# A change to a kernel

A Trainium2 kernel in raw Bass. Each change is traced through the code before it is run; then its result is given, and at the end why.

## The inputs

From the reference program:

~~~python
kernel_name = 'mk_early_fusion_embed_d2_tok_img512_r4_c29094'
~~~

The reference program's inputs, by name, type and shape:

~~~text
x: float32 [32, 3, 224, 224]
x_txt: int32 [32, 77]
L0_tok_conv_w: float32 [768, 128]
L0_tok_conv_b: float32 [128]
L0_tok_cls_token: float32 [1, 1, 128]
L0_tok_pos_embed: float32 [1, 197, 128]
L0_tok_ln1_w: float32 [4, 128]
L0_tok_ln1_b: float32 [4, 128]
L0_tok_qkv_w: float32 [4, 128, 384]
L0_tok_qkv_b: float32 [4, 384]
L0_tok_proj_w: float32 [4, 128, 128]
L0_tok_proj_b: float32 [4, 128]
L0_tok_ln2_w: float32 [4, 128]
L0_tok_ln2_b: float32 [4, 128]
L0_tok_fc1_w: float32 [4, 128, 256]
L0_tok_fc1_b: float32 [4, 256]
L0_tok_fc2_w: float32 [4, 256, 128]
L0_tok_fc2_b: float32 [4, 128]
L0_tok_norm_w: float32 [128]
L0_tok_norm_b: float32 [128]
L0_txt_word2sememe: float32 [8000, 512]
L0_txt_W: float32 [512, 128]
L0_attn_w_qkv: float32 [384, 128]
L0_attn_w_agg: float32 [128, 128]
L0_attn_b_agg: float32 [128]
L0_ffn_ln_in_g: float32 [128]
L0_ffn_ln_in_b: float32 [128]
L0_ffn_router_w: float32 [128, 16]
L0_ffn_router_b: float32 [16]
L0_ffn_ew1: float32 [16, 128, 512]
L0_ffn_eb1: float32 [16, 512]
L0_ffn_ew2: float32 [16, 512, 128]
L0_ffn_eb2: float32 [16, 128]
L0_ffn_sw1: float32 [128, 256]
L0_ffn_sb1: float32 [256]
L0_ffn_sw2: float32 [256, 128]
L0_ffn_sb2: float32 [128]
L0_ffn_ff_ln_g: float32 [128]
L0_ffn_ff_ln_b: float32 [128]
L0_ffn_ff_w1: float32 [128, 512]
L0_ffn_ff_b1: float32 [512]
L0_ffn_ff_w2: float32 [512, 128]
L0_ffn_ff_b2: float32 [128]
L1_attn_W_qkv: float32 [128, 384]
L1_attn_b_qkv: float32 [384]
L1_attn_W_out: float32 [128, 128]
L1_attn_b_out: float32 [128]
L1_attn_W_gate: float32 [128, 128]
L1_attn_b_gate: float32 [128]
L1_attn_pos_bias: float32 [43, 8]
L1_attn_scale_embed: float32 [43, 16]
L1_attn_if_gain: float32 [8]
L1_attn_disp_amp: float32 [8]
L1_ffn_Wg: float32 [128, 8]
L1_ffn_W1: float32 [8, 128, 256]
L1_ffn_b1: float32 [8, 256]
L1_ffn_W2: float32 [8, 256, 128]
L1_ffn_b2: float32 [8, 128]
~~~

## The kernel

This version passes the check below. Parts that the changes do not touch are left out, as marked.

~~~python
import math
from contextlib import ExitStack
import concourse.bass as bass
from concourse import mybir
F32 = mybir.dt.float32
BF16 = mybir.dt.bfloat16
I32 = mybir.dt.int32
ACT = mybir.ActivationFunctionType
ALU = mybir.AluOpType
AX = mybir.AxisListType
P = 128
BATCH = 32
HEADS, HD = 8, 16
SLOT = 32
EPS = 1e-5
RSQRT_MAGIC = float(0x5F3759DF)
class Semaphores:
    FIRST = 110
    def __init__(self, nc, ctx):
        self.nc, self.ctx, self.next = nc, ctx, self.FIRST
    def take(self, name):
        self.next += 1
        return self.ctx.enter_context(self.nc.semaphore(name, num=self.next - 1))
    def finish(self):
        self.nc.all_engine_barrier(sems_to_clear=range(self.FIRST, self.next))
class Geometry:
    def __init__(self, tokens):
        self.tokens = tokens
        self.tiles = -(-tokens // P)
        self.start = [t * P for t in range(self.tiles - 1)] + [tokens - P]
        self.own = [0] * (self.tiles - 1) + [P - (tokens - (self.tiles - 1) * P)]
def rsqrt(e, linked, v, y, s):
    linked(e.tensor_scalar(y.bitcast(I32), v.bitcast(I32), -0.5, RSQRT_MAGIC, ALU.mult, ALU.add))
    for _ in range(3):
        linked(e.tensor_tensor(s, y, y, ALU.mult))
        linked(e.scalar_tensor_tensor(s, s, -0.5, v, ALU.mult, ALU.mult))
        linked(e.scalar_tensor_tensor(y, s, 1.5, y, ALU.add, ALU.mult))
def chain(e, sig):
    count = [0]
    def linked(ins):
        count[0] += 1
# ... lines 42 to 48 stand in the diff
    N = layers * rounds
    mlp = "fc1" in w
    wide = nt * T <= 512
    jobs = [(h, list(range(nt))) for h in range(HEADS)] if wide else \
        [(h, [t]) for h in range(HEADS) for t in range(nt)]
    Jb = len(jobs)
    J = G * Jb
    JW = (nt if wide else 1) * T
    QUAD = len(jobs) // 2
    PV_LAG = 3
    SLOTS = 10 if wide else 20
    FIRST_S = 18 if wide else 26
    FC_GAP = 4 if mlp else 0
    PER = J + FC_GAP
    FIRST_ST = PER + (4 if wide else 14)
    LAST_STATS = FIRST_ST + J + PV_LAG + 10
    assert not mlp or 2 * PER + 14 > LAST_STATS
    def order_of():
        tick = {}
        def put(at, *ev):
            tick.setdefault(at, []).append(ev)
        for k in range(N):
            r = k * PER
            for g in range(G):
# ... lines 73 to 84 left out
                for j in range(g * Jb, (g + 1) * Jb):
                    put(r + FIRST_ST + j, "st", k, g, j)
                    if j % QUAD == QUAD - 1:
                        put(r + FIRST_ST + j + PV_LAG, "pv", k, g, j)
                end = r + FIRST_ST + (g + 1) * Jb + PV_LAG
                put(end - 1, "os", k, g, 0)
                put(end + 2, "o", k, g, 0)
                put(end + 5, "oT", k, g, 0)
                put(end + 8, "proj", k, g, 0)
                if mlp:
                    c = r + LAST_STATS
                    put(end + 10, "statsC", k, g, 0)
                    put(c + 4 + 3 * g, "z2", k, g, 0)
# ... lines 98 to 104 stand in the diff
            order += tick[t]
        return order
    order = order_of()
    two = 1 if wide else 2
    NGB = 3 if wide else 2
    needs = {"yT": 1, "qk": two, "v": 1, "m": 1, "o": two, "oT": 1, "proj": 1, "y2T": 1, "fc1": 1, "fc2": 1}
    use, uses = {}, 0
    for ev, k, g, _ in order:
        for i in range(needs.get(ev, 0)):
            use[ev, k, g, i] = (uses % NGB, uses // NGB)
# ... lines 115 to 117 left out
    with ExitStack() as ctx:
        sems = Semaphores(nc, ctx)
        def sb(name, shape, dt=F32):
            return ctx.enter_context(nc.sbuf_tensor(f"{tag}_{name}", shape, dt))
        def signal(name):
            return sems.take(f"{tag}_{name}")
        LW = min(layers, 2)
        Wqk = sb("Wqk", [P, LW, 2 * P])
        Wv = sb("Wv", [P, LW, P])
        bvm = sb("bvm", [P, LW, nt, P])
# ... lines 128 to 149 left out
        OS = sb("OS", [P, 2, T])
        RD = sb("RD", [P, 8 * nt])
        ON = sb("ON", [P, G, nt, P])
        OT = sb("OT", [P, G, nt, P])
        if mlp:
# ... lines 155 to 166 stand in the diff
        scr = nc.dram_tensor(f"{tag}_scr", (G, 2, 3, P, T), BF16).ap()
        gready = [signal(f"gready{i}") for i in range(NGB)]
        gfree = [signal(f"gfree{i}") for i in range(NGB)]
        z_ready = signal("z_ready")
# ... lines 171 to 191 left out
        h2_biased = signal("h2_biased")
        hid_ready = signal("hid_ready")
        rs_ready = signal("rs_ready")
        own = signal("own")
# ... lines 196 to 201 stand in the diff
                     (bvm[:, to, :, :], w["bvm"][l]), (colsA[:, to, :], w["cols"][l]),
                     (rowp[:, to, :], w["rows"][l:l + 1, 0, :].to_broadcast([P, P])), (Wp[:, to, :], w["proj"][l])]
            if mlp:
                loads += [(W1[:, to, :], w["fc1"][l]), (W2[:, to, :, :], w["fc2"][l].rearrange("(c a) b -> a c b", a=P)),
                          (rowf[:, to, :], w["rows"][l:l + 1, 1, :].to_broadcast([P, P]))]
            return loads
        NW = len(weight_loads(0))
        def weights_of(e, k, g):
            if k % rounds == 0 and g == 0:
                l = k // rounds
                e.wait_ge(weights_in[l % LW], 16 * NW * (l // LW + 1))
        def image(k, g):
            return H[:, k % rounds * G + g, :, :]
        def bank_of(e, key):
            b, n = use[key]
            if n > 0:
                e.wait_ge(gfree[b], n)
            return GB[b], gready[b]
        def filled(e, key):
            b, n = use[key]
            e.wait_ge(gready[b], n + 1)
            return GB[b], gfree[b]
        with nc.Block(no_gpsimd_drain=True) as block:
# ... lines 225 to 230 stand in the diff
                for ev, k, g, j in order:
                    l = k // rounds
                    u = k * G + g
                    if ev == "yT" and g == 0 and k % rounds == 4 and 2 <= l + 1 < layers:
                        b, n = use["fc2", l * rounds - 1, G - 1, 0]
                        e.wait_ge(gfree[b], n + 1)
# ... lines 237 to 242 stand in the diff
                            e.wait_ge(stacked[g], 96 * k)
                        e.dma_start(scr[g].rearrange("x p c t -> c x p t"), parts[:, g, :, :, :]).then_inc(spilled[g], 16)
                    if ev == "stack":
                        e.wait_ge(spilled[g], 16 * (k + 1))
# ... lines 247 to 253 left out
                                            scr[g, x, part:part + n, :, :]
                                            .rearrange("p (d h) t -> (p d) h t", h=HEADS)).then_inc(stacked[g], 16)
                    if ev == "m":
                        e.wait_ge(mT_ready, u + 1)
# ... lines 258 to 263 stand in the diff
                    lw, q, u = k // rounds % LW, k % 2, k * G + g
                    if ev in ("yT", "y2T"):
                        if ev == "yT":
                            weights_of(e, k, g)
# ... lines 268 to 272 left out
                        bank, done = bank_of(e, (ev, k, g, 0))
                        for t in range(nt):
                            mm = e.transpose(bank[:, geo.start[t]:geo.start[t] + P], z[:, t, :], ident[:, :])
                        mm.then_inc(done, 1)
                    if ev == "qk":
                        e.wait_ge(yT_ready, u + 1)
                        for x in range(2):
                            if x < two:
                                bank, done = bank_of(e, (ev, k, g, x))
# ... lines 282 to 284 left out
                            if x == 1 or not wide:
                                mm.then_inc(done, 1)
                    if ev == "v":
                        bank, done = bank_of(e, (ev, k, g, 0))
# ... lines 289 to 291 left out
                        mm.then_inc(done, 1)
# ... lines 293 to 316 left out
                    if ev == "m":
                        e.wait_ge(mp_ready, u + 1)
                        bank, done = bank_of(e, (ev, k, g, 0))
# ... lines 320 to 323 left out
                        mm.then_inc(done, 1)
# ... lines 325 to 339 left out
                    if ev == "o":
                        e.wait_ge(os_ready, u + 1)
                        for x in range(2):
                            if x < two:
                                bank, done = bank_of(e, (ev, k, g, x))
# ... lines 345 to 348 left out
                            if x == 1 or not wide:
                                mm.then_inc(done, 1)
                        e.wait_ge(done, use[ev, k, g, two - 1][1] + 1)
                        e.sem_inc(o_turned, 1)
                    if ev == "oT":
                        e.wait_ge(on_ready, u + 1)
                        bank, done = bank_of(e, (ev, k, g, 0))
                        for t in range(nt):
                            mm = e.transpose(bank[:, t * P:(t + 1) * P], ON[:, g, t, :], ident[:, :])
                        mm.then_inc(done, 1)
                    if ev == "proj":
                        e.wait_ge(oT_ready, u + 1)
                        bank, done = bank_of(e, (ev, k, g, 0))
# ... lines 362 to 364 left out
                        mm.then_inc(done, 1)
                    if ev == "fc1":
                        e.wait_ge(y2T_ready, u + 1)
                        bank, done = bank_of(e, (ev, k, g, 0))
# ... lines 369 to 371 left out
                        mm.then_inc(done, 1)
                    if ev == "fc2":
                        e.wait_ge(hid_ready, u + 1)
                        bank, done = bank_of(e, (ev, k, g, 0))
# ... lines 376 to 380 left out
                        mm.then_inc(done, 1)
            @block.scalar
            def _(e):
                def turned(k, g, ev, dst, wcol, bcol, ready):
                    bank, free = filled(e, (ev, k, g, 0))
                    cols = colsA[:, k // rounds % LW, :]
                    e.activation(dst, bank[:, 0:T], ACT.Identity, scale=cols[:, wcol:wcol + 1],
                                 bias=cols[:, bcol:bcol + 1]).then_inc(ready, 1)
                    e.wait_ge(ready, k * G + g + 1)
                    e.sem_inc(free, 1)
                e.wait_ge(prepared, 1)
                for ev, k, g, j in order:
                    lw, u = k // rounds % LW, k * G + g
                    if ev == "z":
                        e.wait_ge(rs_ready, k + 1)
# ... lines 396 to 401 stand in the diff
                    if ev == "y2T":
                        turned(k, g, ev, y2T[:, g, :], 4, 5, y2T_ready)
                    if ev == "qk":
                        if k > 0:
                            e.wait_ge(split2, 2 * (u - G + 1))
                        for x in range(2):
# ... lines 408 to 410 left out
                            a = e.activation(qk32[:, g, x, :], bank[:, at:at + T], ACT.Identity,
                                             bias=colsA[:, lw, x:x + 1])
# ... lines 413 to 415 left out
                        e.wait_ge(gfree[b], n + 1)
# ... lines 417 to 436 left out
                    if ev == "oT":
                        bank, free = filled(e, (ev, k, g, 0))
                        e.activation(OT[:, g, :, :].rearrange("p t c -> p (t c)"), bank[:, 0:nt * P],
                                     ACT.Identity).then_inc(oT_ready, 1)
                        e.wait_ge(oT_ready, u + 1)
                        e.sem_inc(free, 1)
                    if ev == "fc1":
                        bank, free = filled(e, (ev, k, g, 0))
                        for x in range(2):
                            a = e.activation(hid[:, g, x, :], bank[:, x * T:(x + 1) * T], ACT.Gelu,
                                             bias=colsA[:, lw, 6 + x:7 + x])
                        a.then_inc(free, 1)
                        b, n = use[ev, k, g, 0]
                        e.wait_ge(gfree[b], n + 1)
# ... lines 451 to 454 left out
            def _(e):
                for ev, k, g, j in order:
                    lw, u = k // rounds % LW, k * G + g
                    if ev == "qk":
                        weights_of(e, k, g)
                        e.wait_ge(qk_ready, u + 1)
                        if k > 0:
                            e.wait_ge(spilled[g], 16 * k)
                        for x in range(2):
                            e.tensor_copy(parts[:, g, x, 2 * x, :], qk32[:, g, x, :]).then_inc(split1, 1)
                        for x in range(2):
                            e.wait_ge(split1, 2 * u + 1 + x)
                            e.tensor_tensor(rest[:, g, x, :], qk32[:, g, x, :], parts[:, g, x, 2 * x, :],
                                            ALU.subtract).then_inc(split2, 1)
                        e.wait_ge(split2, 2 * u + 2)
                        e.tensor_copy(parts[:, g, :, 1, :], rest[:, g, :, :]).then_inc(split3, 1)
                        e.wait_ge(split3, u + 1)
# ... lines 472 to 477 stand in the diff
                    if ev == "y2T":
                        e.wait_ge(z2_ready, u + 1)
                        e.tensor_tensor(image(k, g), image(k, g), rowf[:, lw:lw + 1, :].to_broadcast([P, nt, P]),
                                        ALU.add).then_inc(h2_biased, 1)
            @block.vector
            def _(e):
                linked, links = chain(e, own)
                A, C = 0, G * nt
                def statistics(h, at, half):
                    for t in range(nt):
                        ins = e.bn_stats(st6[:, half * nt + t, :], h[:, t, :])
                    linked(ins)
                    for t in range(nt):
                        ins = e.bn_aggr(mv[:, at + t, :], st6[:, half * nt + t, :])
                    linked(ins)
# ... lines 493 to 499 stand in the diff
                                            mask[:, t:t + 1].unsqueeze(2).to_broadcast([P, G, HEADS]))
                ins.then_inc(prepared, 1)
                for ev, k, g, j in order:
# ... lines 503 to 513 stand in the diff
                            linked(e.tensor_scalar(var[:, n0:n1], mv[:, n0:n1, 1], EPS, None, ALU.add))
                            rsqrt(e, linked, var[:, n0:n1], rs[:, n0:n1], tmp[:, n0:n1])
                            e.scalar_tensor_tensor(nm[:, n0:n1], mv[:, n0:n1, 0], -1.0, rs[:, n0:n1],
                                                   ALU.mult, ALU.mult).then_inc(rs_ready, 1)
                    if ev == "z2":
                        if k > 0:
                            e.wait_ge(y2T_ready, u - G + 1)
                        for t in range(nt):
                            at = (G + g) * nt + t
                            ins = e.tensor_scalar(Z2[:, g, t, :], image(k, g)[:, t, :], mv[:, at, 0:1],
# ... lines 524 to 537 left out
                    if ev == "s":
# ... lines 539 to 544 left out
                        if j % Jb == Jb - 1:
# ... lines 546 to 549 left out
                            e.tensor_tensor(Mp[:, g, :, 2, :], Mr[:, g, :, :], Mp[:, g, :, 1, :],
                                            ALU.subtract).then_inc(mp_ready, 1)
# ... lines 552 to 563 left out
                    if ev == "o":
# ... lines 565 to 571 left out
                        for x in range(0 if wide else 2):
# ... lines 573 to 576 left out
                            e.tensor_tensor(
                                ON[:, g, :, x * 64:(x + 1) * 64].rearrange("p t (h d) -> p t h d", d=HD),
                                o4[:, :, :, 0:HD], rd.unsqueeze(3).to_broadcast([P, nt, 4, HD]),
                                ALU.mult).then_inc(free, 1)
                        b, n = use[ev, k, g, two - 1]
                        e.wait_ge(gfree[b], n + 1)
                        e.sem_inc(on_ready, 1)
                    if ev == "proj":
# ... lines 585 to 590 left out
                        e.wait_ge(gfree[b], n + 1)
                    if ev == "fc2":
                        e.wait_ge(h2_biased, u + 1)
                        bank, free = filled(e, (ev, k, g, 0))
                        e.tensor_tensor(image(k, g), bank[:, 0:nt * P].rearrange("p (t c) -> p t c", c=P),
                                        image(k, g), ALU.add).then_inc(free, 1)
        sems.finish()
def moe_phase(nc, tag, src, dst, cfg, w, ident):
    E, chunks, act, inner = cfg["experts"], cfg["chunks"], cfg["act"], cfg["inner"]
    S, F = cfg.get("shared", 0), cfg.get("ff_chunks", 0)
    HW = chunks * P
# ... lines 602 to 604 left out
    tokens = src.shape[0]
# ... lines 606 to 613 left out
    SG, GT, SC = 8, 4, 2
    NSG, NG = -(-NTI // SG), -(-NTI // GT)
    NSC = -(-NSG // SC)
    ZR, XR, YR, WR_, HR, RING, YGR, YTR = 3, 6, 4, 5, 2, 16, 3, 4
# ... lines 618 to 621 left out
    with ExitStack() as ctx:
        sems = Semaphores(nc, ctx)
        def sb(name, shape, dt=F32):
            return ctx.enter_context(nc.sbuf_tensor(f"{tag}_{name}", shape, dt))
        def signal(name):
            return sems.take(f"{tag}_{name}")
# ... lines 628 to 648 left out
        before = sb("before", [P, P])
# ... lines 650 to 667 left out
        moved = sb("moved", [P, SG, 2])
# ... lines 669 to 671 left out
        st6 = sb("st6", [P, SC * SG, 6])
        mv = sb("mv", [P, SC * SG, 2])
        var = sb("var", [P, SC * SG])
        rs = sb("rs", [P, SC * SG])
        tmp = sb("tmp", [P, SC * SG])
# ... lines 677 to 714 left out
        TB, GB, HB, YB = banks[0:2], banks[2:4], banks[4:6], banks[6:8]
        zs = nc.dram_tensor(f"{tag}_zs", (ROWS, P), F32).ap()
        ys = nc.dram_tensor(f"{tag}_ys", (NT * SW, P), F32).ap()
        x_in = [signal(f"x_in{i}") for i in range(NSC)]
# ... lines 719 to 721 left out
        own = signal("own")
# ... lines 723 to 763 left out
        out_ready = signal("out_ready")
        stored = signal("stored")
# ... lines 766 to 786 left out
        def pad(e, half):
            e.wait_ge(nrow_ready, 1)
            for x in range(half, E, 2):
                at = e.value_load(nrow[0:1, x:x + 1], min_val=0, max_val=E * CAP - SW)
                e.dma_start(zs[bass.ds(at, SW), :].rearrange("(b p) c -> p b c", p=P),
                            zeros[:, :].unsqueeze(1).to_broadcast([P, NB, P])).then_inc(padded, 16)
        with nc.Block() as block:
            @block.sync
            def _(e):
                for to, fr in x_loads[0]:
                    e.dma_start(to, fr).then_inc(x_in[0], 16)
                for to, fr in w_loads:
                    e.dma_start(to, fr).then_inc(w_in, 16)
                for i in range(1, NSC):
                    for to, fr in x_loads[i]:
                        e.dma_start(to, fr).then_inc(x_in[i], 16)
                for to, fr in we_loads:
                    e.dma_start(to, fr).then_inc(we_in, 16)
                e.wait_ge(set_up, 1)
                e.dma_start(zs[E * CAP:ROWS, :].rearrange("(k p) c -> p k c", p=P),
                            zeros[:, :].unsqueeze(1).to_broadcast([P, (E - 1) * NB, P])).then_inc(padded, 16)
# ... lines 808 to 811 left out
                def store(j):
# ... lines 813 to 826 left out
                for g in range(NG):
                    e.wait_ge(out_ready, g + 1)
# ... lines 829 to 836 left out
            def _(e):
# ... lines 838 to 1273 left out
                def finish(g):
                    nt, t0 = len(group_of[g]), group_of[g][0]
                    e.wait_ge(f_filled, g + 1)
                    e.tensor_tensor(X[:, t0:t0 + nt, :], YB[g % 2][:, 0:nt * P].rearrange("p (t c) -> p t c", c=P),
                                    X[:, t0:t0 + nt, :], ALU.add).then_inc(out_ready, 1)
# ... lines 1279 to 1312 left out
    rounds = [[(4 * r + 3 - x, 0) for x in range(4)] for r in range(len(near) // 4)]
    rounds.append([(o, far[0]) for o in reversed(far[0:3])] + [(far[3], far[3])])
    rounds.append([(o, o) for o in far[4:]])
    place = {o: (r // 4, x, r % 4) for r, four in enumerate(rounds) for x, (o, _) in enumerate(four)}
    return rounds, place
def dilated_phase(nc, tag, src, dst, w, ident):
    T = w["tokens"]
    geo = Geometry(T)
    nt = geo.tiles
    OFF = offsets_of(T)
    NO = len(OFF)
    NS, FOUR, B, LB = 3, 4, BATCH, 4
    PAD = OFF[-1]
    QUADS = -(-NO // FOUR)
    BBS, AVS, PRS, RING = 3, 5, 4, 3
    rounds, place = dilated_rounds(OFF)
    NR = len(rounds)
# ... lines 1330 to 1332 left out
    with ExitStack() as ctx:
        sems = Semaphores(nc, ctx)
        def sb(name, shape, dt=F32):
            return ctx.enter_context(nc.sbuf_tensor(f"{tag}_{name}", shape, dt))
        def signal(name):
            return sems.take(f"{tag}_{name}")
# ... lines 1339 to 1371 left out
        st6 = sb("st6", [P, nt, 6])
        mv = sb("mv", [P, 2, LB * nt, 2])
        var = sb("var", [P, LB * nt])
        rs = sb("rs", [P, LB * nt])
        tmp = sb("tmp", [P, LB * nt])
        banks = [ctx.enter_context(nc.psum_tensor(f"{tag}_ps{i}", [P, 512], F32)) for i in range(8)]
        SB, BB, AB, GB = banks[0:3], banks[3:6], banks[6], banks[7]
        x_in = [signal(f"x_in{b}") for b in range(B // LB)]
        loaded = signal("loaded")
        built = signal("built")
        own = signal("own")
# ... lines 1383 to 1404 left out
        out_ready = signal("out_ready")
        stored = signal("stored")
# ... lines 1407 to 1429 left out
        SC = [1 + 9 * r // 4 for r in range(NR)]
# ... lines 1431 to 1470 left out
        with nc.Block() as block:
            @block.sync
            def _(e):
                def batch(b):
                    for t in range(nt):
                        e.dma_start(X[:, b * LB:(b + 1) * LB, t, :],
                                    srcb[b * LB:(b + 1) * LB, geo.start[t]:geo.start[t] + P, :]
                                    .rearrange("b p c -> p b c")).then_inc(x_in[b], 16)
                batch(0)
                for to, fr in loads:
                    e.dma_start(to, fr).then_inc(loaded, 16)
                for b in range(1, B // LB):
                    batch(b)
                for g in range(B):
                    e.wait_ge(out_ready, g + 1)
                    e.dma_start(dstb[g, 0:(nt - 1) * P, :].rearrange("(t p) c -> p t c", p=P),
                                X[:, g, 0:nt - 1, :]).then_inc(stored, 16)
                    e.dma_start(dstb[g, (nt - 1) * P:T, :], X[geo.own[-1]:P, g, nt - 1, :]).then_inc(stored, 16)
                e.wait_ge(stored, 32 * B)
            @block.tensor
            def _(e):
# ... lines 1492 to 1506 left out
                for ev, g, i in pe_order:
# ... lines 1508 to 1519 left out
                    if ev == "sc":
# ... lines 1521 to 1529 left out
                        for x in sorted(range(len(rounds[i])), key=lambda x: -rounds[i][x][1]):
                            o, c = rounds[i][x]
                            s, gr, _ = place[o]
# ... lines 1533 to 1591 left out
            def _(e):
                e.wait_ge(loaded, 16 * len(loads))
                e.wait_ge(built, 2)
                for ev, g, i in act_order:
                    if ev == "yT":
                        e.wait_ge(g_filled, filled[ev, g, 0])
                        e.activation(yT[:, g % 2, :], GB[:, 0:T], ACT.Identity).then_inc(yT_ready, 1)
                    if ev == "qkv":
                        e.wait_ge(g_filled, filled[ev, g, i])
                        if i < 3:
                            to = (q[:, g % RING, :], kpad[:, g % RING, PAD:], vpad[:, g % RING, PAD:])[i]
                            e.activation(to, GB[:, 0:T], ACT.Identity, bias=cols[:, i:i + 1]).then_inc(qkv_ready, 1)
                        else:
                            e.activation(gt[:, g % RING, :], GB[:, 0:T], ACT.Tanh, scale=0.5,
                                         bias=cols[:, 5:6]).then_inc(qkv_ready, 1)
                            e.wait_ge(qkv_ready, 4 * (g + 1))
                            e.activation(gt[:, g % RING, :], gt[:, g % RING, :], ACT.Identity, scale=cols[:, 6:7],
                                         bias=cols[:, 6:7]).then_inc(gt_ready, 1)
                    if ev == "mT":
                        e.wait_ge(g_filled, filled[ev, g, 0])
                        e.activation(mT[0:HEADS, :], GB[0:HEADS, 0:T], ACT.Identity).then_inc(mT_ready, 1)
                    if ev == "spread":
# ... lines 1614 to 1616 left out
                        e.activation(R[:, g % 2, :], GB[:, 0:T], ACT.Identity).then_inc(r_copied, 1)
# ... lines 1618 to 1623 left out
            def _(e):
                e.wait_ge(loaded, 16 * len(loads))
                e.wait_ge(built, 2)
                for ev, g, i in pool_order:
                    if ev == "pv" and (i % FOUR == 3 or i == NO - 1):
                        n, c = i % FOUR + 1, OFF[i // FOUR * FOUR]
                        quad = g * QUADS + i // FOUR
                        e.wait_ge(av_ready, g * NO + i + 1)
                        av = AV[:, quad % AVS, :, :]
                        if n == FOUR:
                            pairs = av.rearrange("p (a b) t -> p a b t", b=2)
                            e.tensor_tensor(pairs[:, :, 0, c:T], pairs[:, :, 0, c:T], pairs[:, :, 1, c:T], ALU.add)\
                                .then_inc(half_ready, 1)
                        else:
                            e.tensor_tensor(av[:, 0, c:T], av[:, 0, c:T], av[:, 1, c:T], ALU.add)\
                                .then_inc(half_ready, 1)
                        e.wait_ge(half_ready, quad + 1)
                        e.tensor_tensor(av[:, 0, c:T], av[:, 0, c:T], av[:, 2, c:T], ALU.add).then_inc(quad_ready, 1)
                    if ev == "spread":
                        e.wait_ge(gt_ready, g + 1)
                        e.wait_ge(r_copied, g + 1)
                        e.tensor_tensor(R[:, g % 2, :], gt[:, g % RING, :], R[:, g % 2, :], ALU.mult)\
                            .then_inc(r_ready, 1)
                    if ev == "bias":
                        e.wait_ge(z_ready, g + 1)
                        e.tensor_tensor(X[:, g, :, :], X[:, g, :, :], bo[:, :].unsqueeze(1).to_broadcast([P, nt, P]),
                                        ALU.add).then_inc(x_biased, 1)
            @block.vector
            def _(e):
                linked, _n = chain(e, own)
# ... lines 1654 to 1657 left out
                e.wait_ge(loaded, 16 * len(loads))
# ... lines 1659 to 1669 left out
                for ev, g, i in dve_order:
                    if ev == "st":
                        if g % LB == 0:
                            e.wait_ge(x_in[g // LB], 16 * nt)
# ... lines 1674 to 1706 left out
                    if ev == "mx":
                        e.wait_ge(prod_used, (g + 1) * NR)
# ... lines 1709 to 1724 left out
                    if ev == "pv":
# ... lines 1726 to 1734 left out
                        e.tensor_tensor(AV[:, quad % AVS, i % FOUR, c:T], BB[j % BBS][:, c:T],
                                        vpad[:, g % RING, at + c:at + T], ALU.mult).then_inc(av_ready, 1)
                    if ev == "gated":
                        e.wait_ge(r_ready, g + 1)
                        e.wait_ge(av_used, (g + 1) * QUADS)
                        e.tensor_tensor(og[:, g % 2, :], AB[:, 0:T], R[:, g % 2, :], ALU.mult).then_inc(og_ready, 1)
                    if ev == "proj":
                        e.wait_ge(x_biased, g + 1)
                        e.wait_ge(g_filled, filled[ev, g, 0])
                        e.tensor_tensor(X[:, g, :, :], GB[:, 0:nt * P].rearrange("p (t c) -> p t c", c=P),
                                        X[:, g, :, :], ALU.add).then_inc(out_ready, 1)
        sems.finish()
def embed_phase(nc, H, hA, w, ident):
    geo = Geometry(IMAGE)
    nt, T = geo.tiles, geo.tokens
    KC = w["conv"].shape[0] // P
    S, SEM = TEXT, 512
    NC = SEM // P
    PAIRS, SLOTS, BANKS, TOS = BATCH // 2, 4, 3, 4
    with ExitStack() as ctx:
        sems = Semaphores(nc, ctx)
        def sb(name, shape, dt=F32):
            return ctx.enter_context(nc.sbuf_tensor(f"emb_{name}", shape, dt))
        def signal(name):
            return sems.take(f"emb_{name}")
# ... lines 1760 to 1774 left out
        stored = [signal(f"stored{i}") for i in range(TOS)]
# ... lines 1776 to 1782 left out
        own = signal("own")
        idx_in = signal("idx_in")
        idx_ready = signal("idx_ready")
        loaded = signal("loaded")
        set_up = signal("set_up")
        rowsA = hA.rearrange("(b t) c -> b t c", b=BATCH)
# ... lines 1789 to 1791 left out
        with nc.Block() as block:
            @block.sync
            def _(e):
                e.dma_start(idx[:, :], w["idx"]).then_inc(idx_in, 16)
                e.dma_start(XI[:, 0, :, :, :], w["x"][0]).then_inc(arrived[0], 16)
                for to, fr in loads:
                    e.dma_start(to, fr).then_inc(loaded, 16)
                for i in range(1, SLOTS):
                    e.dma_start(XI[:, i, :, :, :], w["x"][i]).then_inc(arrived[i], 16)
                for b in range(BATCH):
                    e.wait_ge(TO_ready, b + 1)
                    e.dma_start(rowsA[b, T:T + S, :], TO[:, b % TOS, :]).then_inc(stored[b % TOS], 16)
                    i = b // 2 + SLOTS
                    if b % 2 == 1 and i < PAIRS:
                        e.wait_ge(emb_filled, b + 1)
                        e.dma_start(XI[:, i % SLOTS, :, :, :], w["x"][i]).then_inc(arrived[i % SLOTS], 16)
                for i in range(TOS):
                    e.wait_ge(stored[i], 16 * (BATCH // TOS))
            @block.gpsimd
            def _(e):
                e.wait_ge(idx_ready, 1)
                for b in range(BATCH):
                    e.indirect_dma_start(TX[:, b, :], None, w["table"],
                                         bass.IndirectOffsetOnAxis(ap=idx[:, b:b + 1], axis=0))\
                        .then_inc(gathered[b], 16)
                for b in range(BATCH):
                    e.wait_ge(gathered[b], 16)
                e.dma_reset(range(gathered[0].num, gathered[-1].num + 1))
            @block.tensor
            def _(e):
                e.wait_ge(loaded, 16 * len(loads))
# ... lines 1823 to 1852 left out
            def _(e):
                for b in range(BATCH + 1):
                    if b < BATCH:
                        e.wait_ge(xb_filled, b + 1)
                        if b > 1:
                            e.wait_ge(yb_filled, b - 1)
                        e.activation(TXT[:, b % 2, :, :].rearrange("p c s -> p (c s)"), XB[b % 2][:, 0:NC * S],
                                     ACT.Identity).then_inc(TXT_ready, 1)
                    if b > 0:
                        y = b - 1
                        e.wait_ge(yb_filled, y + 1)
                        e.wait_ge(sum_ready, y + 1)
                        if y >= TOS:
                            e.wait_ge(stored[y % TOS], 16 * (y // TOS))
                        e.activation(TO[:, y % TOS, :], YB[y % 2][0:S, 0:P], ACT.Identity,
                                     scale=sums[:, y:y + 1]).then_inc(TO_ready, 1)
            @block.vector
            def _(e):
                linked, _n = chain(e, own)
                e.wait_ge(idx_in, 16)
                e.tensor_scalar(low[:, :], idx[:, :], 0.0, float(w["vocab"]), ALU.is_lt, ALU.mult)\
                    .then_inc(set_up, 1)
                e.wait_ge(set_up, 1)
                e.tensor_tensor(idx[:, :], idx[:, :], low[:, :], ALU.add).then_inc(set_up, 1)
                e.wait_ge(set_up, 2)
                e.tensor_scalar(idx[:, :], idx[:, :], 0.0, float(w["vocab"] - 1), ALU.max, ALU.min)\
                    .then_inc(idx_ready, 1)
                e.wait_ge(loaded, 16 * len(loads))
                linked(e.tensor_tensor(base[:, :, :], base[:, :, :], pos[:, :, :], ALU.add))
                for b in range(BATCH):
                    e.wait_ge(emb_filled, b + 1)
                    e.tensor_tensor(H[:, b, :, :], EB[b % BANKS][:, 0:nt * P].rearrange("p (t c) -> p t c", c=P),
                                    base[:, :, :], ALU.add).then_inc(h_ready, 1)
                    e.wait_ge(gathered[b], 16)
                    linked(e.tensor_reduce(sums[:, b:b + 1], TX[:, b, :], AX.X, ALU.add))
                    linked(e.tensor_scalar(sums[:, b:b + 1], sums[:, b:b + 1], 1e-6, P ** -0.5,
# ... lines 1889 to 1974 stand in the diff
    hA, hB, hC, hD = (nc.dram_tensor(f"h{x}", (BATCH * TOKENS, P), F32).ap() for x in "ABCD")
    flat = out.rearrange("b t c -> (b t) c")
    with ExitStack() as ctx:
        ident = ctx.enter_context(nc.sbuf_tensor("ident", [P, P], F32))
        identb = ctx.enter_context(nc.sbuf_tensor("identb", [P, P], BF16))
        ident_in = ctx.enter_context(nc.semaphore("ident_in"))
        with nc.Block() as block:
            @block.sync
            def _(e):
                e.dma_start(ident[:, :], d["ident"]).then_inc(ident_in, 16)
            @block.vector
            def _(e):
                e.wait_ge(ident_in, 16)
                e.tensor_copy(identb[:, :], ident[:, :])
        with nc.sbuf_tensor("H", [P, BATCH, 2, P], F32) as H:
            embed_phase(nc, H, hA, dict(conv=d["conv_w"], base=d["emb_base"], pos=d["pos"], W=d["txt_W"],
                                        idx=d["idx"], table=d["table"], vocab=d["table"].shape[0],
# ... lines 1992 to 2006 stand in the diff
        dilated_phase(nc, "dil", hC, hD, {**{k[4:]: v for k, v in d.items() if k.startswith("dil_")},
                                          "tokens": TOKENS}, ident)
        moe_phase(nc, "moe1", hD, flat, dict(experts=8, chunks=2, width=2 * P, act=ACT.Gelu_apprx_tanh, inner=False,
                                             temperature=1.0),
                  {k[5:]: v for k, v in d.items() if k.startswith("moe1_")}, ident)
def kernel(**inputs):
# ... lines 2013 to 2025 left out
    def dispatch_consts(experts, tokens, width):
        tiles = -(-tokens // width)
        at = np.arange(P, dtype=np.float32)
# ... lines 2029 to 2033 left out
    def keys_mask(tokens):
        geo = Geometry(tokens)
# ... lines 2036 to 2038 left out
    def value_bias(bias, tokens):
        geo = Geometry(tokens)
        rows = np.zeros((P, geo.tiles, P), np.float32)
# ... lines 2042 to 2044 left out
    OFF = offsets_of(TOKENS)
    NO, NS = len(OFF), 3
    rounds, place = dilated_rounds(OFF)
# ... lines 2048 to 2054 left out
        at, x, slot = place[o]
# ... lines 2056 to 2073 left out
    layers = range(4)
# ... lines 2075 to 2126 left out
~~~

## The check

Each version is built for the chip and then run in the instruction-level simulator with its race detector on. The run must end, and the outputs must be finite and agree with the reference within bounds. A version can fail by a data race, a semaphore race, a deadlock, NaN or inf, wrong values, a read of memory that it has not written, or a refusal by the build. The simulator fills memory that was never written with NaN and refuses most reads of bytes that still belong to an earlier tile.

## Change 1, to the kernel above

~~~diff
--- before.py
+++ after.py
@@ -42,7 +42,7 @@
         ins.then_inc(sig, 1)
         e.wait_ge(sig, count[0])
     return linked, count
-def attention_phase(nc, tag, H, tokens, group, layers, w, ident, identb, mask_in):
+def attention_phase(nc, tag, H, tokens, group, layers, w, ident, identb, mask_in, source=None, result=None, norm=None):
     geo = Geometry(tokens)
     T, nt = tokens, geo.tiles
     G, rounds = group, BATCH // group
@@ -98,7 +98,13 @@
                     put(c + 19 + g, "y2T", k, g, 0)
                     put(r + FIRST_ST + J + PER + g, "fc1", k, g, 0)
                     put(r + FIRST_ST + J + PER + 5 + 2 * g, "fc2", k, g, 0)
-        for k in range(N + 3):
+                    if k >= N - rounds:
+                        put(r + 3 * PER + 7 + 2 * g, "statsD", k, g, 0)
+                        put(r + 3 * PER + 17 + 4 * g, "zD", k, g, 0)
+                        put(r + 3 * PER + 20 + 4 * g, "storeD", k, g, 0)
+                else:
+                    put(end + 10, "store", k, g, 0)
+        for k in range(N + 5):
             put((k - 1) * PER + 14, "rsqrt", k, 0, 0)
         order = []
         for t in sorted(tick):
@@ -155,12 +161,14 @@
             Z2 = sb("Z2", [P, G, nt, P])
             y2T = sb("y2T", [P, G, T])
             hid = sb("hid", [P, G, 2, T])
-        st6 = sb("st6", [P, 2 * nt, 6])
-        mv = sb("mv", [P, 2 * G * nt, 2])
-        var = sb("var", [P, 2 * G * nt])
-        rs = sb("rs", [P, 2 * G * nt])
-        nm = sb("nm", [P, 2 * G * nt])
-        tmp = sb("tmp", [P, 2 * G * nt])
+            Wn = sb("Wn", [P, 2, P])
+            NR = sb("NR", [P, G, nt, P])
+        st6 = sb("st6", [P, 3 * nt, 6])
+        mv = sb("mv", [P, 3 * G * nt, 2])
+        var = sb("var", [P, 3 * G * nt])
+        rs = sb("rs", [P, 3 * G * nt])
+        nm = sb("nm", [P, 3 * G * nt])
+        tmp = sb("tmp", [P, 3 * G * nt])
         banks = [ctx.enter_context(nc.psum_tensor(f"{tag}_ps{i}", [P, 512], F32)) for i in range(8)]
         SB, GB = banks[0:4], banks[8 - NGB:8]
         OB = [banks[4][:, 0:T], banks[4][:, 2 * P:2 * P + T]] if wide else [banks[4][:, 0:T], banks[5][:, 0:T]]
@@ -196,6 +204,11 @@
         weights_in = [signal(f"weights_in{x}") for x in range(LW)]
         ready = signal("ready")
         prepared = signal("prepared")
+        x_in = [signal(f"x_in{x}") for x in range(BATCH // 4 if source is not None else 0)]
+        n_ready = signal("n_ready")
+        n_scaled = signal("n_scaled")
+        n_done = signal("n_done")
+        stored = [signal(f"stored{g}") for g in range(G)]
         def weight_loads(l):
             to = l % LW
             loads = [(Wqk[:, to, :], w["qkv"][l, :, 0:2 * P]), (Wv[:, to, :], w["qkv"][l, :, 2 * P:3 * P]),
@@ -225,6 +238,14 @@
             @block.sync
             def _(e):
                 e.dma_start(mask[:, :], mask_in).then_inc(ready, 16)
+                if norm is not None:
+                    e.dma_start(Wn[:, :, :], norm.rearrange("(o a) b -> o (a b)", o=1).to_broadcast([P, 2 * P]))\
+                        .then_inc(ready, 16)
+                for x in range(len(x_in)):
+                    for t in range(nt):
+                        e.dma_start(H[:, 4 * x:4 * x + 4, t, :],
+                                    source[4 * x:4 * x + 4, geo.start[t]:geo.start[t] + P, :]
+                                    .rearrange("b p c -> p b c")).then_inc(x_in[x], 16)
                 for l in range(LW):
                     for dst, src in weight_loads(l):
                         e.dma_start(dst, src).then_inc(weights_in[l], 16)
@@ -237,6 +258,18 @@
                         e.wait_ge(weights_in[(l + 1) % LW], 16 * NW * ((l + 1) // LW))
                         for dst, src in weight_loads(l + 1):
                             e.dma_start(dst, src).then_inc(weights_in[(l + 1) % LW], 16)
+                    if ev in ("store", "storeD"):
+                        if ev == "store":
+                            b, n = use["proj", k, g, 0]
+                            e.wait_ge(gfree[b], n + 1)
+                            rows = image(k, g)
+                        else:
+                            e.wait_ge(n_done, u - (N - rounds) * G + 1)
+                            rows = NR[:, g, :, :]
+                        for t in range(nt):
+                            o = geo.own[t]
+                            e.dma_start(result[k % rounds * G + g, geo.start[t] + o:geo.start[t] + P, :],
+                                        rows[o:P, t, :]).then_inc(stored[g], 16)
                     if ev == "split":
                         e.wait_ge(parts_ready, 2 * (u + 1))
                         if k > 0:
@@ -258,6 +291,8 @@
                         for p in range(3):
                             e.dma_start(QS[96 + p:97 + p, k % 2, g, :, :], MT[p * HEADS:(p + 1) * HEADS, g, :])\
                                 .then_inc(m_stacked[g], 16)
+                for g in range(G):
+                    e.wait_ge(stored[g], 16 * nt * rounds)
             @block.tensor
             def _(e):
                 for ev, k, g, j in order:
@@ -396,6 +431,15 @@
                         at = g * nt + j
                         e.activation(Z[:, g, j, :], image(k, g)[:, j, :], ACT.Identity, scale=rs[:, at:at + 1],
                                      bias=nm[:, at:at + 1]).then_inc(z_ready, 1)
+                    if ev == "zD":
+                        e.wait_ge(rs_ready, k + 5)
+                        if k > N - rounds:
+                            e.wait_ge(stored[g], 16 * nt * (k - N + rounds))
+                        for t in range(nt):
+                            at = (2 * G + g) * nt + t
+                            a = e.activation(NR[:, g, t, :], image(k, g)[:, t, :], ACT.Identity, scale=rs[:, at:at + 1],
+                                             bias=nm[:, at:at + 1])
+                        a.then_inc(n_ready, 1)
                     if ev == "yT":
                         weights_of(e, k, g)
                         turned(k, g, ev, yT[:, g, :], 2, 3, yT_ready)
@@ -472,6 +516,15 @@
                         for x in range(2):
                             e.tensor_tensor(parts[:, g, x, 2 - 2 * x, :], rest[:, g, x, :], parts[:, g, x, 1, :],
                                             ALU.subtract).then_inc(parts_ready, 1)
+                    if ev == "zD":
+                        done = u - (N - rounds) * G + 1
+                        e.wait_ge(ready, 32)
+                        e.wait_ge(n_ready, done)
+                        e.tensor_tensor(NR[:, g, :, :], NR[:, g, :, :], Wn[:, 0:1, :].to_broadcast([P, nt, P]),
+                                        ALU.mult).then_inc(n_scaled, 1)
+                        e.wait_ge(n_scaled, done)
+                        e.tensor_tensor(NR[:, g, :, :], NR[:, g, :, :], Wn[:, 1:2, :].to_broadcast([P, nt, P]),
+                                        ALU.add).then_inc(n_done, 1)
                     if ev == "split":
                         e.tensor_tensor(image(k, g), image(k, g), rowp[:, lw:lw + 1, :].to_broadcast([P, nt, P]),
                                         ALU.add).then_inc(h_biased, 1)
@@ -493,7 +546,7 @@
                 e.memset(KS[96:128, :, :, :, :], -1.0)
                 linked(e.memset(VA[:, :, :, :, :, :], 0.0))
                 linked(e.memset(table[:, :], 0.0))
-                e.wait_ge(ready, 16)
+                e.wait_ge(ready, 32 if norm is not None else 16)
                 for b in range(2):
                     for t in range(nt):
                         ins = e.tensor_copy(VA[:, b, :, t, :, HD],
@@ -503,11 +556,22 @@
                     lw, q, u = k // rounds % LW, k % 2, k * G + g
                     if ev == "statsC":
                         statistics(image(k, g), C + g * nt, 1)
+                    if ev == "statsD":
+                        b, n = use["fc2", k, g, 0]
+                        e.wait_ge(gfree[b], n + 1)
+                        statistics(image(k, g), (2 * G + g) * nt, 2)
                     if ev == "statsA":
+                        if x_in:
+                            e.wait_ge(x_in[(k * G + g) // 4], 16 * nt)
                         statistics(image(k, g), A + g * nt, 0)
                     if ev == "rsqrt":
                         n0 = A if 0 <= k < N else C
                         n1 = 2 * G * nt if mlp and 0 <= k - 3 < N else G * nt
+                        if mlp and k - 4 >= N - rounds:
+                            n1 = 3 * G * nt
+                            n0 = 2 * G * nt if k - 3 >= N else n0
+                            if k - 4 > N - rounds:
+                                e.wait_ge(n_ready, (k - 4 - N + rounds) * G)
                         if n0 < n1:
                             if k > 0:
                                 e.wait_ge(z_ready, min(k, N) * G * nt)
@@ -1889,86 +1953,6 @@
                                            ALU.add, ALU.mult))
                     e.reciprocal(sums[:, b:b + 1], sums[:, b:b + 1]).then_inc(sum_ready, 1)
         sems.finish()
-def final_norm_phase(nc, H, hA, wb, group=4):
-    geo = Geometry(197)
-    nt, T, G, rounds = geo.tiles, geo.tokens, group, BATCH // group
-    with ExitStack() as ctx:
-        sems = Semaphores(nc, ctx)
-        def sb(name, shape):
-            return ctx.enter_context(nc.sbuf_tensor(f"fin_{name}", shape, F32))
-        W = sb("W", [P, 2, P])
-        N = sb("N", [P, G, nt, P])
-        st6 = sb("st6", [P, G, nt, 6])
-        mv = sb("mv", [P, G, nt, 2])
-        var, rs, tmp = (sb(x, [P, G * nt]) for x in ("var", "rs", "tmp"))
-        n_ready = sems.take("fin_n_ready")
-        out_ready = sems.take("fin_out_ready")
-        own = sems.take("fin_own")
-        stored = sems.take("fin_stored")
-        loaded = sems.take("fin_loaded")
-        rowsA = hA.rearrange("(b t) c -> b t c", b=BATCH)
-        with nc.Block() as block:
-            @block.sync
-            def _(e):
-                e.dma_start(W[:, :, :], wb.rearrange("(o a) b -> o (a b)", o=1).to_broadcast([P, 2 * P]))\
-                    .then_inc(loaded, 16)
-                e.wait_ge(loaded, 16)
-        with nc.Fori(0, rounds) as r:
-            with nc.Block(no_gpsimd_drain=True) as block:
-                @block.vector
-                def _(e):
-                    linked, _n = chain(e, own)
-                    def h(g):
-                        return H[:, bass.ds(r * G + g, 1), :, :].rearrange("p o t c -> p (o t) c")
-                    for g in range(G):
-                        for t in range(nt):
-                            ins = e.bn_stats(st6[:, g, t, :], h(g)[:, t, :])
-                    linked(ins)
-                    for g in range(G):
-                        for t in range(nt):
-                            ins = e.bn_aggr(mv[:, g, t, :], st6[:, g, t, :])
-                    linked(ins)
-                    linked(e.tensor_scalar(var[:, :], mv[:, :, :, 1].rearrange("p g t -> p (g t)"), EPS, None,
-                                           ALU.add))
-                    rsqrt(e, linked, var[:, :], rs[:, :], tmp[:, :])
-                    for g in range(G):
-                        for t in range(nt):
-                            ins = e.tensor_scalar(N[:, g, t, :], h(g)[:, t, :], mv[:, g, t, 0:1],
-                                                  rs[:, g * nt + t:g * nt + t + 1], ALU.subtract, ALU.mult)
-                        linked(ins)
-                        e.tensor_tensor(N[:, g, :, :], N[:, g, :, :],
-                                        W[:, 0:1, :].to_broadcast([P, nt, P]), ALU.mult).then_inc(n_ready, 1)
-                @block.gpsimd
-                def _(e):
-                    for g in range(G):
-                        e.wait_ge(n_ready, g + 1)
-                        e.tensor_tensor(N[:, g, :, :], N[:, g, :, :], W[:, 1:2, :].to_broadcast([P, nt, P]),
-                                        ALU.add).then_inc(out_ready, 1)
-                @block.sync
-                def _(e):
-                    for g in range(G):
-                        e.wait_ge(out_ready, g + 1)
-                        to = rowsA[bass.ds(r * G + g, 1)].rearrange("o t c -> (o t) c")
-                        e.dma_start(to[0:P, :], N[:, g, 0, :]).then_inc(stored, 16)
-                        e.dma_start(to[P:T, :], N[geo.own[1]:P, g, 1, :]).then_inc(stored, 16)
-                    e.wait_ge(stored, 32 * G)
-            nc.all_engine_barrier(sems_to_clear=range(n_ready.num, stored.num + 1))
-        sems.finish()
-def move_phase(nc, tag, H, geo, rows, store):
-    with ExitStack() as ctx:
-        sems = Semaphores(nc, ctx)
-        moved = sems.take(f"{tag}_moved")
-        r = rows.rearrange("(b t) c -> b t c", b=BATCH)
-        with nc.Block() as block:
-            @block.sync
-            def _(e):
-                for t in range(geo.tiles):
-                    s, o = geo.start[t], geo.own[t] if store else 0
-                    out = r[:, s + o:s + P, :].rearrange("b p c -> p b c")
-                    sb = H[o:P, :, t, :]
-                    e.dma_start(*((out, sb) if store else (sb, out))).then_inc(moved, 16)
-                e.wait_ge(moved, 16 * geo.tiles)
-        sems.finish()
 IMAGE, TEXT = 197, 77
 TOKENS = IMAGE + TEXT
 def build(nc, d, out):
@@ -1992,15 +1976,15 @@
                                         x=d["x"]), ident)
             attention_phase(nc, "vit", H, IMAGE, 4, 4,
                             dict(qkv=d["vit_qkv"], proj=d["vit_proj"], cols=d["vit_cols"], rows=d["vit_rows"],
-                                 bvm=d["vit_bvm"], fc1=d["vit_fc1"], fc2=d["vit_fc2"]), ident, identb, d["mask_image"])
-            final_norm_phase(nc, H, hA, d["norm_wb"])
+                                 bvm=d["vit_bvm"], fc1=d["vit_fc1"], fc2=d["vit_fc2"]), ident, identb, d["mask_image"],
+                            result=hA.rearrange("(b t) c -> b t c", b=BATCH), norm=d["norm_wb"])
         with nc.sbuf_tensor("H3", [P, BATCH, 3, P], F32) as H:
-            move_phase(nc, "in0", H, Geometry(TOKENS), hA, False)
             attention_phase(nc, "att", H, TOKENS, 2, 1,
                             dict(qkv=d["att_qkv"], proj=d["att_proj"], cols=d["att_cols"], rows=d["att_rows"],
                                  bvm=d["att_bvm"]),
-                            ident, identb, d["mask_all"])
-            move_phase(nc, "out0", H, Geometry(TOKENS), hB, True)
+                            ident, identb, d["mask_all"],
+                            source=hA.rearrange("(b t) c -> b t c", b=BATCH),
+                            result=hB.rearrange("(b t) c -> b t c", b=BATCH))
         moe_phase(nc, "moe0", hB, hC, dict(experts=16, chunks=4, width=P, act=ACT.Silu, inner=True, shared=2,
                                            shared_scale=0.25, ff_chunks=4, temperature=0.7),
                   {k[5:]: v for k, v in d.items() if k.startswith("moe0_")}, ident)
~~~

### Trace

**Step 1. The diff in order.**
- Signature: adds `source`, `result`, `norm`.
- Order: adds "statsD", "zD", "storeD" for the last layer with mlp, "store" without mlp, and two more "rsqrt" entries.
- SBUF: adds `Wn` and `NR` under mlp. `st6`, `mv`, `var`, `rs`, `nm`, `tmp` grow from two parts to three.
- Semaphores: adds `x_in[]`, `n_ready`, `n_scaled`, `n_done`, `stored[g]`.
- Sync: loads `Wn` (on `ready`) and `H` (on `x_in`), issues the stores, and waits on `stored` at the end.
- Scalar: "zD". GpSimd: "zD". Vector: `ready` at 32, "statsD", an `x_in` wait, new `rsqrt` bounds.
- Removed: `final_norm_phase` and both `move_phase` calls.

**Step 2. Schedule numbers for vit.**
T=197, nt=2, and 394 <= 512 gives wide. G=4, rounds=8, N=32, J=32, PER=36, FIRST_ST=40. Relative to r, "fc2" sits at 40+32+36+5+2g = 113+2g. "statsD" sits at 108+7+2g = 115+2g, so it follows its own fc2 in `order`. "rsqrt" of index k+4 sits at (k+3)*36+14 = r+122, after the last statsD at r+121. "zD" comes at r+125+4g and "storeD" at r+128+4g. The new events are absent from `needs`, so they take no bank, and every engine walks one list.

**Step 3. Does every rs_ready count exist?**
"zD" waits `rs_ready` at k+5, which is reached by rsqrt indices 0..k+4. For k=24 this is index 28: n0=0, and n1=3*4*2=24 covers A, C and D. For k=31 it is index 35: k-3=32>=N gives n0=16, n1=24, so the body runs and increments. Indices 32..34 take n0=8, n1=24. Index 36 is superfluous: it waits `n_ready` >= (36-4-24)*4 = 32. Exactly 8*4=32 zD increments exist, so it ends. Its result is never read. In att, C=G*nt equals n1 for k>=N, so the extra indices do nothing and take no wait.

**Step 4. Reuse of rs and nm part D.**
Index 29 overwrites columns 16..23, which scalar reads for k=24. The line `e.wait_ge(n_ready, (k - 4 - N + rounds) * G)` gives 4, one increment for each g of round 24. Index 28 has no earlier reader. The increment sits on the last of two ACTIVATEs; ScalarE is strict FIFO, so t=0 is read before it. `mv` and `st6` part 2 are touched by vector only, with `linked` between writer and reader. Indices agree: statsD writes `(2 * G + g) * nt`, zD reads `(2 * G + g) * nt + t`, maximum 23 of 24 columns, and `st6` reaches 2*2+1=5 of 6.

**Step 5. Is the image final when statsD reads it?**
Vector's fc2 addition does `.then_inc(free, 1)`, and statsD waits `gfree[b]` >= n+1 for that same use. The next user of the bank increments only later, so n+1 cannot be reached without this addition. That is the completion wait needed for a same-engine read after write; the Trainium skill's VectorE page says its DRAIN alone does not make such a read safe. Scalar's read follows through `rs_ready`. Rounds 24..31 belong to the last layer, so nothing writes these images later.

**Step 6. The life of NR[g].**
Scalar writes it and `n_ready` rises. GpSimd waits `n_ready` at u-96+1: 1 for k=24, g=0, and 32 for k=31, g=3. It multiplies, waits `n_scaled`, adds, and `n_done` follows. The wait between the two Pool instructions is present. Sync waits `n_done` and issues two stores on `stored[g]`. At k=25, zD waits `stored[g]` >= 32, which is both stores of round 24 and nothing else, since the next stores cannot be issued before zD. A middle trip, k=28, waits 128 = 4 rounds of 32. The final wait is 16*2*8=256, and eight rounds supply it. The operands are fp32 in SBUF, legal for GpSimd.

**Step 7. `ready` at 32.**
Two DMAs raise it to 32, mask and `Wn`. Vector and GpSimd both wait the full value with norm; att has only the mask and waits 16. The partial-completion hazard of a shared DMA semaphore does not arise at the full sum. Any further wait on `ready` in the omitted lines is not visible.

**Step 8. Loading H in att.**
T=274, nt=3, G=2, N=16, starts 0, 128, 146. Eight `x_in` semaphores each receive three DMAs, 48 in all, and statsA waits 16*nt=48. The index (k*2+g)//4 is 0 for u=0..3, 3 for u=15, and 7 for u=31. Vector is the first reader; scalar's "z" follows `rs_ready`, and the later in-place additions follow the attention chain. Shapes match: [128,4,128] on both sides.

**Step 9. The att "store".**
It comes at end+10, after "proj" at end+8, and waits `gfree` at the proj use's n+1. The printed end of the vector branch is `e.wait_ge(gfree[b], n + 1)`; the addition itself is in omitted lines. With one layer, no later event writes that image. Stores: own=[0,0,110], giving rows 0:128, 128:256 and 146+110=256:274. The final wait is 16*3*16=768 per g, and sixteen rounds supply it. For vit, own[1]=59 gives rows 128:197, start 69+59=128, matching the removed code.

**Step 10. Can the new sync waits close a cycle?**
Sync now blocks on proj or on `n_done` before later "split" and "stack" entries. The store depends only on entries earlier in `order`. The zD wait on `stored[g]` looks one PER back: storeD at r+128+4g against r+36+125+4g. The rsqrt wait on `n_ready` looks at zD r+137 at the latest, from r+158. Every new edge points backwards.

**Step 11. Phase boundaries.**
The removed `move_phase` calls waited for their DMAs. Their role is taken by the `x_in` waits and the final `stored` waits, followed by `sems.finish()`. So hA is complete before att reads it, and `H3` may reuse `H`. Text rows 197:274 come from embed, which waits on its own stores. With `no_gpsimd_drain=True`, GpSimd's last `n_done` is still consumed by sync before the end.

**Step 12. Space and names.**
Growth in vit is `Wn` 1 KiB, `NR` 4*2*128*4 = 4 KiB and a few hundred bytes; att grows by about 216 bytes. The full total cannot be formed from the printed lines, though vit's `H` is 32 KiB against 48 KiB in att. Semaphores grow by 3+4 in vit and 3+8+2 in att, from 110 upward; the full count is not printed. `image`, `use` and `N` are in scope where used.

**Step 13. Weighing.**
No printed line yields a fault. The riskiest access is the rewriting of `rs`/`nm` part D while scalar may still read it; `e.wait_ge(n_ready, (k - 4 - N + rounds) * G)` closes it. The reuse of `NR` is closed by the `stored[g]` wait. What remains is unseen: total space and hidden waits on `ready`. The forecast is a pass.

Verdict before the run: it passes the check (chance of passing: 87 in 100).

### Result

The version passed the check. It also gave the right result on a Trainium2 chip.

## Why change 1 passed

A near version failed with a data race:

~~~text
RaceCondition: Single-core race (core 0)
READ(H) without proper synchronization with prior op WRITE(H) which is DVE instruction #4256, but this READ is only synchronized with DVE instructions through #4255.
Prior Instruction I-36748 : DVE TensorTensor wait:S[vit_gready0]>=401 out=[dt.float32@H_set+4352:[[8192, 128], [1, 256]]] in=[dt.float32@vit_ps5_set:[[512, 128], [1, 256]], dt.float32@H_set+4352:[[8192, 128], [1, 256]]] op=AluOpType.add  update:S[vit_gfree0]++1
Current Instruction I-36753 : DVE BNStats out=[dt.float32@vit_st6_set+24:[[36, 128], [1, 6]]] in=[dt.float32@H_set+4352:[[8192, 128], [1, 128]]] 
  F
~~~

From that version to this one:

~~~diff
--- before.py
+++ after.py
@@ -558,4 +558,6 @@
                         statistics(image(k, g), C + g * nt, 1)
                     if ev == "statsD":
+                        b, n = use["fc2", k, g, 0]
+                        e.wait_ge(gfree[b], n + 1)
                         statistics(image(k, g), (2 * G + g) * nt, 2)
                     if ev == "statsA":
~~~

The place where this could most easily have broken is the read of the residual image by "statsD". The last write of that image is vector's "fc2" addition, which ends in `.then_inc(free, 1)` and is not itself `linked`, so nothing there makes vector wait for it. `e.wait_ge(gfree[b], n + 1)`, with `b, n` taken from `use["fc2", k, g, 0]`, waits for exactly that increment before `statistics` reads the image.

The near version lacked these two lines. Its message names the DVE TensorTensor that adds `vit_ps5_set` into `H_set+4352`, and a BNStats reading the same place.
- In elements, 4352 = 17*256, which is image 17: k=28, g=1.
- `vit_st6_set+24` is row 4 = 2*nt, the part that only "statsD" uses.
- The writer waited `vit_gready0` >= 401, so n is 400. This version waits `gfree[0]` >= 401, which that writer's `vit_gfree0` increment supplies.

The deciding rule comes from the message: the read is "only synchronized with DVE instructions through #4255", so queue order on the vector engine does not count as completion. The Trainium skill's VectorE page agrees that its DRAIN does not make a same-engine read after write safe. Whether the near version goes wrong on the chip is not run.

The trace in hindsight. The forecast was right. Step 5 decided it: it tied the statsD read to the fc2 addition through `gfree[b]` at n+1 and named the same-engine hazard that the near version hit. Step 13 ranked the reuse of `rs`/`nm` part D as the riskiest access, while the near run failed at the read from step 5.

Step 7 (further waits on `ready`), step 9 (the att proj addition) and step 12 (total space, semaphore count) rested on left-out lines. The build and simulator pass settles that space and semaphores suffice and that the detector finds the att store ordered. The chip run shows a right result there.

To carry over. When a new vector read of a buffer is placed after a vector write that only signals another semaphore, check for a wait or an explicit drain between them that covers that write, because order on the vector queue is not completion.
